# A change to a kernel

A Trainium2 kernel in Tile for eight cores. Each change is traced through the code before it is run; then its result is given, and at the end why.

## The inputs

From the reference program:

~~~python
kernel_name = 'mk_prb_d1_jaxref_r8_0d6f52'
_drawn_inputs = setup_float32
def setup_float32(seed: int=0):
    np.random.seed(seed)
    _w = jnp.asarray
    def _L0_attn_setup():
        import jax, jax.numpy as jnp
        import numpy as np
        DIM_IN, DIM_K, DIM_V, N_QUERY = (128, 128, 128, 8)
        def _kaiming_uniform(key, shape):
            fan_in = shape[-2] if len(shape) > 1 else shape[-1]
            gain = 1.0 / np.sqrt(3.0)
            bound = gain * np.sqrt(3.0 / fan_in)
            return jax.random.uniform(key, shape, jnp.float32, -bound, bound)
        key = jax.random.key(0)
        kx, kq, kk, kv, ko = jax.random.split(key, 5)
        x = jax.random.normal(kx, (4, 256, DIM_IN), dtype=jnp.float32)
        proj_q = _kaiming_uniform(kq, (N_QUERY, DIM_IN, DIM_K))
        proj_k = _kaiming_uniform(kk, (DIM_IN, DIM_K))
        proj_v = _kaiming_uniform(kv, (DIM_IN, DIM_V))
        proj_o = _kaiming_uniform(ko, (N_QUERY, DIM_IN, DIM_V))
        return {'x': x, 'proj_q': proj_q, 'proj_k': proj_k, 'proj_v': proj_v, 'proj_o': proj_o}
    _L0_attn_in = _L0_attn_setup()
    def _L0_ffn_setup():
        import jax, jax.numpy as jnp
        import numpy as np
        A, M, H = (4, 128, 128)
        E, N = (8, 512)
        key = jax.random.key(0)
        kx, k1, k2 = jax.random.split(key, 3)
        x = jax.random.normal(kx, (A, M, H), dtype=jnp.float32)
        w1 = jax.random.normal(k1, (E, H, N), dtype=jnp.float32) * 0.02
        w2 = jax.random.normal(k2, (E, N, H), dtype=jnp.float32) * 0.02
        return {'x': x, 'w1': w1, 'w2': w2}
    _L0_ffn_in = _L0_ffn_setup()
    _d = {'L0_attn_x': _L0_attn_in['x'], 'L0_attn_proj_q': _L0_attn_in['proj_q'], 'L0_attn_proj_k': _L0_attn_in['proj_k'], 'L0_attn_proj_v': _L0_attn_in['proj_v'], 'L0_attn_proj_o': _L0_attn_in['proj_o'], 'L0_ffn_w1': _L0_ffn_in['w1'], 'L0_ffn_w2': _L0_ffn_in['w2']}
    _x0 = _d['L0_attn_x']
    _d['L0_attn_x'] = jax.random.normal(jax.random.fold_in(jax.random.key(0), 1), (8, 1024, 128), dtype=_x0.dtype)
    del _x0
    return _d
def setup_float32(seed=0):
    import zlib
    import numpy as np
    out = dict(_drawn_inputs(seed))
    spreads = {}
    factors = {}
    for name, (base, spread) in spreads.items():
        noise = np.random.default_rng([zlib.crc32(name.encode()), seed]).standard_normal(out[name].shape)
        drawn = base * np.exp(spread * noise) if base else spread * noise
        out[name] = jnp.asarray(drawn.astype(out[name].dtype))
    for name, factor in factors.items():
        out[name] = (out[name] * factor).astype(out[name].dtype)
    return out
def setup_inputs():
    return {k: jnp.asarray(v).astype(jnp.bfloat16) for k, v in setup_float32(0).items()}
~~~

## The kernel

This version passes the check below.

~~~python
from contextlib import ExitStack
import concourse.bass as bass
from concourse import mybir
from concourse.libnrt import PhysicalAddress, get_dma_mask_from_physical, logical_to_physical_core_id
from concourse.masks import make_identity
BF = mybir.dt.bfloat16
F32 = mybir.dt.float32
ACT = mybir.ActivationFunctionType
ALU = mybir.AluOpType
ET = mybir.EngineType
CORES = ("core_a", "core_b", "hbm")
NH = 8
NB = 8
CB = 2
NC = NB // CB
CQ = CB * 128
SHIFT = 50.0
LIMIT = 110.0 ** 2
AX = mybir.AxisListType.X
GROUP = [list(range(8))]
def input_shard_spec():
    return {
        "L0_attn_x": (CORES, None, None),
        "L0_ffn_w1": (CORES, None, None),
        "L0_ffn_w2": (CORES, None, None),
    }
def kernel(tc, ins, outs):
    nc = tc.nc
    x = ins["L0_attn_x"][0].rearrange("(p j) d -> p j d", j=NB)
    wq, wk = ins["L0_attn_proj_q"], ins["L0_attn_proj_k"]
    wv, wo = ins["L0_attn_proj_v"], ins["L0_attn_proj_o"]
    w1, w2 = ins["L0_ffn_w1"][0], ins["L0_ffn_w2"][0]
    out = outs[0][:, :, :].rearrange("r (p j) d -> p r (j d)", j=NB)
    with ExitStack() as ctx:
        const = ctx.enter_context(tc.sbuf_pool(name="const", bufs=1))
        ptp = ctx.enter_context(tc.sbuf_pool(name="ptp", bufs=4))
        small = ctx.enter_context(tc.sbuf_pool(name="small", bufs=4))
        ring = ctx.enter_context(tc.psum_pool(name="ring", bufs=3))
        accp = ctx.enter_context(tc.psum_pool(name="accp", bufs=2))
        def ctile(shape, dt, name):
            return const.tile(shape, dt, name=name)
        xt = ctile([128, NB, 128], BF, "xt")
        wk_t = ctile([128, 128], BF, "wk_t")
        wv_t = ctile([128, 128], BF, "wv_t")
        wo_t = ctile([128, 4, 2, 128], BF, "wo_t")
        wq_t = ctile([128, NH, 128], BF, "wq_t")
        w1_t = ctile([128, 512], BF, "w1_t")
        w2_t = ctile([128, 4, 128], BF, "w2_t")
        wor = wo[:, :, :].rearrange("(a two) d v -> a (two d) v", two=2).rearrange("a (p e) v -> p a e v", e=2)
        wqr = wq[:, :, :].rearrange("h d k -> d h k")
        nc.sync.dma_start(out=xt[:, 0:4], in_=x[:, 0:4])
        nc.scalar.dma_start(out=xt[:, 4:8], in_=x[:, 4:8])
        nc.sync.dma_start(out=wo_t[:], in_=wor)
        nc.scalar.dma_start(out=wv_t[:], in_=wv[:, :])
        nc.scalar.preload_act_table_set("natural_log_exp_and_others")
        nc.sync.dma_start(out=wk_t[:], in_=wk[:, :])
        nc.sync.dma_start(out=wq_t[:, 0:4], in_=wqr[:, 0:4])
        nc.sync.dma_start(out=wq_t[:, 4:8], in_=wqr[:, 4:8])
        nc.sync.dma_start(out=w1_t[:], in_=w1[:, :])
        nc.sync.dma_start(out=w2_t[:], in_=w2[:, :].rearrange("(c n) h -> n c h", n=128))
        warm = ctile([128, 512], BF, "warm")
        nc.vector.memset(warm[:], 0.0)
        eps_t = ctile([128, 1], F32, "eps_t")
        nc.vector.memset(eps_t[:], 1e-5)
        ident = ctile([128, 128], BF, "ident")
        make_identity(nc, ident[:])
        va = ctile([128, NB, NH, 130], BF, "va")
        nc.gpsimd.memset(va[:, :, :, 128:129], 1.0)
        ones = ctile([128, 1], BF, "ones")
        nc.vector.memset(ones[:], 1.0)
        mean_w = ctile([128, 1], BF, "mean_w")
        nc.vector.memset(mean_w[:], 1.0 / 512)
        xn = ctile([128, NB, 128], BF, "xn")
        xnT = ctile([128, NB, 128], BF, "xnT")
        xnTf = xnT[:].rearrange("p j t -> p (j t)")
        kT = ctile([128, NB, 128], BF, "kT")
        qT = ctile([128, NH, 1024], BF, "qT")
        sq = ctile([128, NH, 1024], BF, "sq")
        sqk = ctile([128, 1024], BF, "sqk")
        safe = ctile([128, 4], F32, "safe")
        good = ctile([128, 1], mybir.dt.int32, "good")
        xbar = ctile([128, 1], BF, "xbar")
        nkbar = ctile([128, 1], F32, "nkbar")
        yacc = ctile([128, NB, 128], F32, "yacc")
        yout = ctile([128, NB, 128], BF, "yout")
        every = ctile([128, NC, 8, CQ], BF, "every")
        woT = ctile([128, 1152], BF, "woT")
        bw = ctile([128, NH, 128], BF, "bw")
        ge = ctile([128, 128], BF, "ge")
        gall = ctile([128, 8, 128], BF, "gall")
        g_t = ctile([128, 128], BF, "g_t")
        def slot(dt=F32):
            return ring.tile([128, 1024], dt, name="slot", tag="slot")
        def flat(ap):
            return ap.rearrange("p a b -> p (a b)")
        cc = ctx.enter_context(tc.collective(replica_groups=GROUP, shared_outs=[gall[:], every[:]], sems=1 + NC))
        ctx.enter_context(tc.manual_schedule(engines={ET.PE, ET.Activation, ET.DVE, ET.SP}))
        st = ctile([128, NB, 6], F32, "st")
        mv = ctile([128, NB, 2], F32, "mv")
        lnv = ctile([128, NB], F32, "lnv")
        rstd = ctile([128, NB], F32, "rstd")
        def stats(js):
            for j in js:
                nc.vector.bn_stats(st[:, j], xt[:, j])
        def aggr(js):
            for j in js:
                nc.vector.bn_aggr(mv[:, j], st[:, j])
            sl = slice(js[0], js[-1] + 1)
            nc.scalar.activation(lnv[:, sl], mv[:, sl, 1], ACT.Ln, bias=eps_t[:])
            nc.scalar.activation(rstd[:, sl], lnv[:, sl], ACT.Exp, scale=-0.5)
        def apply(js):
            for j in js:
                nc.vector.tensor_scalar(xn[:, j], xt[:, j], mv[:, j, 0:1], rstd[:, j:j + 1],
                                        ALU.subtract, ALU.mult)
        def transposes(u):
            xps[u] = slot(BF)
            for i in range(4):
                nc.tensor.transpose(xps[u][:, i * 128:(i + 1) * 128], xn[:, 4 * u + i], ident[:])
        def evac_transposes(u):
            nc.vector.tensor_copy(xnTf[:, u * 512:(u + 1) * 512], xps[u][:, 0:512])
        xps = {}
        def evac_to(eng, dst, src):
            if eng == "a":
                nc.scalar.copy(dst, src)
            else:
                nc.vector.tensor_copy(dst, src)
        def wo_transposes(u):
            ps = slot(BF)
            if u == 0:
                nc.tensor.transpose(ps[:, 0:128], wv_t[:], ident[:])
            for i in range(4):
                nc.tensor.transpose(ps[:, 128 + i * 128:256 + i * 128], wo_t[:, 2 * u + i // 2, i % 2], ident[:])
            if u == 0:
                nc.scalar.copy(woT[:, 0:640], ps[:, 0:640])
            else:
                nc.vector.tensor_copy(woT[:, 640:1152], ps[:, 128:640])
        def bw_half(u):
            ps = slot()
            rhs = woT[:, 128 + u * 512:640 + u * 512].rearrange("v (a e p) -> v a p e", a=2, e=2)
            nc.tensor.matmul(ps[:, 0:512], woT[:, 0:128], rhs, start=True, stop=True)
            evac_to("v" if u else "a", flat(bw[:, 4 * u:4 * u + 4]), ps[:, 0:512])
        ps = slot()
        for i in range(7):
            nc.tensor.matmul(ps[:, 0:512], warm[:, 0:128], warm[:], start=True, stop=True)
        stats(range(0, 4))
        aggr(range(0, 4))
        stats(range(4, 8))
        wo_transposes(0)
        apply(range(0, 4))
        transposes(0)
        bw_half(0)
        aggr(range(4, 8))
        evac_transposes(0)
        kps = accp.tile([128, 512], F32, name="acc", tag="acc")
        for j in range(4):
            nc.tensor.matmul(kps[:, 0:1], xn[:, j], mean_w[:], start=(j == 0), stop=(j == 3))
        nc.vector.tensor_copy(xbar[:], kps[:, 0:1])
        nc.tensor.matmul(kps[:, 1:2], wk_t[:], xbar[:], start=True, stop=True)
        nc.vector.tensor_scalar(nkbar[:], kps[:, 1:2], -1.0, None, ALU.mult)
        items = []
        def keys(u):
            ps = accp.tile([128, 512], F32, name="acc", tag="acc")
            nc.tensor.matmul(ps[:], wk_t[:], xnTf[:, u * 512:(u + 1) * 512], start=True, stop=True)
            nc.scalar.activation(flat(kT[:, 4 * u:4 * u + 4]), ps[:], ACT.Identity, bias=nkbar[:])
        def square(eng, dst, src):
            eng.tensor_tensor(dst, src, src, ALU.mult)
        def q_item(c, u, eng, sq_eng=None):
            def fill(ps):
                for i in range(4):
                    nc.tensor.matmul(ps[:, i * CQ:(i + 1) * CQ], wq_t[:, 4 * u + i], xnTf[:, c * CQ:(c + 1) * CQ],
                                     start=True, stop=True)
            def evac(ps):
                q = qT[:, 4 * u:4 * u + 4, c * CQ:(c + 1) * CQ]
                evac_to(eng, q, ps[:].rearrange("p (h q) -> p h q", h=4))
                if sq_eng:
                    square(sq_eng, sq[:, 4 * u:4 * u + 4, c * CQ:(c + 1) * CQ], q)
            items.append((fill, evac, None))
        def v_item(t, u, eng):
            def fill(ps):
                for i in range(2):
                    nc.tensor.matmul(ps[:, i * 512:(i + 1) * 512], xnT[:, 2 * t + i], flat(bw[:, 4 * u:4 * u + 4]),
                                     start=True, stop=True)
            def evac(ps):
                evac_to(eng, va[:, 2 * t:2 * t + 2, 4 * u:4 * u + 4, 0:128],
                        ps[:].rearrange("p (j h d) -> p j h d", j=2, h=4))
            items.append((fill, evac, None))
        def run(item):
            ps = slot()
            item[0](ps)
            item[1](ps)
        nm = ctile([128, 5], BF, "nm")
        nmax = ctile([128, 5], F32, "nmax")
        def norms(ps, col, blocks):
            n = len(blocks)
            for i, b in enumerate(blocks):
                nc.tensor.matmul(ps[:, i:i + 1], b, ones[:], start=True, stop=True)
            nc.vector.reduce_max(nm[:, col:col + 1], ps[:, 0:n], axis=AX)
        def decide(ps, cols):
            n = len(cols)
            for i, c in enumerate(cols):
                nc.tensor.matmul(ps[:, 128 + i * 128:256 + i * 128], nm[:, c:c + 1].to_broadcast([128, 128]), ident[:],
                                 start=True, stop=True)
            nc.vector.reduce_max(nmax[:, cols[0]:cols[-1] + 1],
                                 ps[:, 128:128 + n * 128].rearrange("p (k t) -> p k t", k=n), axis=AX)
            k = cols[-1] - 1
            nc.vector.tensor_scalar(safe[:, k:k + 1], nmax[:, k + 1:k + 2], nmax[:, 0:1], LIMIT, ALU.mult, ALU.is_le)
        def q_squares(h0, h1, c):
            return [sq[:, h, q * 128:(q + 1) * 128] for h in range(h0, h1) for q in range(c * CB, (c + 1) * CB)]
        def bound_items(k, blocks):
            items.append((lambda ps: norms(ps, k + 1, blocks), lambda ps: None, None))
            items.append((lambda ps: decide(ps, [k + 1]), lambda ps: None, None))
        accs = {}
        def s_item(h, c, s):
            state = {}
            def fill(ps):
                for i in range(4):
                    nc.tensor.matmul(ps[:, i * CQ:(i + 1) * CQ], kT[:, s * 4 + i], qT[:, h, c * CQ:(c + 1) * CQ],
                                     start=True, stop=True)
            def evac(ps):
                state["pt"] = pt = ptp.tile([128, 4, CQ], BF, name="pt", tag="pt")
                nc.scalar.activation(flat(pt[:]), ps[:], ACT.Exp, bias=-SHIFT, scale=safe[:, c + h // 4:c + h // 4 + 1] if c == 0 else (safe[:, 2:3] if c == 1 else 1.0))
            def post():
                pt = state["pt"]
                if s == 0:
                    accs[h, c] = accp.tile([128, 512], F32, name="acc", tag="acc")
                acc = accs[h, c]
                for i in range(4):
                    kb = s * 4 + i
                    for qb in range(CB):
                        nc.tensor.matmul(acc[:, qb * 129:(qb + 1) * 129], pt[:, i, qb * 128:(qb + 1) * 128],
                                         va[:, kb, h, 0:129], start=(kb == 0 and qb == 0),
                                         stop=(kb == NB - 1 and qb == CB - 1), skip_group_check=True)
                if s == 1:
                    finish(h, c)
            items.append((fill, evac, post))
        def ffn_fill(ps):
            for j in range(NB):
                nc.tensor.matmul(ps[:, j * 128:(j + 1) * 128], xnT[:, j], g_t[:], start=True, stop=True)
        def ffn_item():
            def evac(ps):
                nc.vector.tensor_tensor(flat(yacc[:, 0:CB]), ps[:, 0:CQ], flat(yacc[:, 0:CB]), ALU.add)
                nc.vector.tensor_tensor(flat(yacc[:, CB:NB]), ps[:, CQ:1024], flat(xt[:, CB:NB]), ALU.add)
            items.append((ffn_fill, evac, None))
        def slow_path():
            ps = slot()
            ffn_fill(ps)
            nc.vector.tensor_tensor(flat(yacc[:]), ps[:], flat(xt[:]), ALU.add)
            m = ctile([128, 1], F32, "slow_m")
            r = ctile([128, 1], F32, "slow_r")
            pb = ctile([128, NB, 128], BF, "slow_p")
            pT = ctile([128, NB, 128], BF, "slow_pT")
            vh = ctile([128, NB, 130], BF, "slow_v")
            qh = ctile([128, 1024], BF, "slow_q")
            with tc.For_i(0, NH) as h:
                nc.vector.tensor_copy(vh[:], va[:, :, bass.ds(h, 1), :].rearrange("p k o d -> p k (o d)"))
                nc.vector.tensor_copy(qh[:], qT[:, bass.ds(h, 1), :].rearrange("p o q -> p (o q)"))
                for b in range(NB):
                    ps = slot()
                    for u in range(2):
                        nc.tensor.matmul(ps[:, u * 512:(u + 1) * 512], qh[:, b * 128:(b + 1) * 128],
                                         flat(kT[:, 4 * u:4 * u + 4]), start=True, stop=True)
                    nc.vector.reduce_max(m[:], ps[:], axis=AX, negate=True)
                    nc.scalar.activation(flat(pb[:]), ps[:], ACT.Exp, bias=m[:])
                    pp = slot(BF)
                    for kb in range(NB):
                        nc.tensor.transpose(pp[:, kb * 128:(kb + 1) * 128], pb[:, kb], ident[:])
                    nc.vector.tensor_copy(flat(pT[:]), pp[:])
                    acc = accp.tile([128, 512], F32, name="acc", tag="acc")
                    for kb in range(NB):
                        nc.tensor.matmul(acc[:, 0:129], pT[:, kb], vh[:, kb, 0:129],
                                         start=(kb == 0), stop=(kb == NB - 1))
                    nc.vector.reciprocal(r[:], acc[:, 128:129])
                    nc.vector.scalar_tensor_tensor(yacc[:, b], acc[:, 0:128], r[:], yacc[:, b], ALU.mult, ALU.add)
            nc.vector.tensor_copy(yout[:, 0:CB], yacc[:, 0:CB])
            nc.vector.memset(kT[:], 0.0)
            nc.vector.memset(va[:, :, :, 0:128], 0.0)
        def finish(h, c):
            acc = accs.pop((h, c))
            rl = small.tile([128, CB], F32, name="rl", tag="rl")
            a = acc[:, 0:CB * 129].rearrange("p (j d) -> p j d", j=CB)
            nc.vector.reciprocal(rl[:], a[:, :, 128])
            for i in range(CB):
                b = c * CB + i
                prev = xt[:, b] if c == 0 and h == 0 else yacc[:, b]
                nc.vector.scalar_tensor_tensor(yout[:, b] if h == NH - 1 else yacc[:, b],
                                               a[:, i, 0:128], rl[:, i:i + 1], prev, ALU.mult, ALU.add)
            if h == NH - 1 and c > 0:
                if c == 1:
                    gather(0)
                gather(c)
        def ffn_weights():
            w1T = ctile([128, 4, 128], BF, "w1T")
            ps = slot(BF)
            for c in range(4):
                nc.tensor.transpose(ps[:, c * 128:(c + 1) * 128], w1_t[:, c * 128:(c + 1) * 128], ident[:])
            nc.vector.tensor_copy(flat(w1T[:]), ps[:, 0:512])
            def second():
                ps = slot()
                for c in range(4):
                    nc.tensor.matmul(ps[:, 0:128], w1T[:, c], w2_t[:, c], start=(c == 0), stop=(c == 3))
                nc.vector.tensor_copy(ge[:], ps[:, 0:128])
                inc = cc.remote_dma_broadcast_einops(gall[:], ge[:], remote_sem=cc.sems[0], repeat="R p f -> S p R f")
                cc.wait_inc(cc.sems[0], inc, acquire=[gall[:]])
            def third():
                gs = ctile([128, 4, 128], F32, "gs")
                nc.vector.tensor_tensor(gs[:], gall[:, 0:4], gall[:, 4:8], ALU.add)
                nc.vector.tensor_tensor(gs[:, 0:2], gs[:, 0:2], gs[:, 2:4], ALU.add)
                nc.vector.tensor_tensor(g_t[:], gs[:, 0], gs[:, 1], ALU.add)
            second.third = third
            return second
        def gather(c):
            mine = flat(yout[:, c * CB:(c + 1) * CB])
            cols = slice(c * CQ, (c + 1) * CQ)
            nc.sync.dma_start(out=out[:, 0, cols], in_=mine)
            for arm in tc.SwitchCoreId([ET.Pool, ET.SP], n=256):
                rank = arm.logical % 8
                phys = [logical_to_physical_core_id(arm.logical - rank + r, arm.node_id_4) for r in range(8)]
                root = [p for p in range(128) if physical(p, arm.node_id_4) == arm.logical - rank][0]
                masks = {}
                for r in range(1, 8):
                    p = [p for p in range(128) if physical(p, arm.node_id_4) == arm.logical - rank + r][0]
                    masks[r] = get_dma_mask_from_physical(p, root)
                if rank == 0:
                    total = sum(bin(m).count("1") for m in masks.values())
                    cc.wait_inc(cc.sems[1 + c], total, acquire=[every[:, c]])
                    nc.sync.dma_start(out=out[:, 1:8, cols], in_=every[:, c, 1:8])
                else:
                    pa = PhysicalAddress.from_phys(root, node_id=arm.node_id_4)
                    cc.remote_dma(every[:, c, rank], mine, remote_sem=cc.sems[1 + c],
                                  pid=pa.pnc, routing_id=pa.rid, dma_engine_mask=masks[rank])
        def physical(p, node):
            from concourse.libnrt import physical_to_logical_core_id
            return physical_to_logical_core_id(p, node)
        keys(0)
        apply(range(4, 8))
        q_item(0, 0, "a")
        run(items.pop())
        v_item(0, 0, "a")
        first_v = items.pop()
        vps = slot()
        first_v[0](vps)
        transposes(1)
        evac_transposes(1)
        keys(1)
        square(nc.vector, sq[:, 0:4, 0:CQ], qT[:, 0:4, 0:CQ])
        square(nc.vector, sqk[:], flat(kT[:]))
        first_v[1](vps)
        v_item(1, 0, "a")
        run(items.pop())
        bps = accp.tile([128, 512], F32, name="acc", tag="acc")
        norms(bps, 1, q_squares(0, 4, 0))
        norms(bps, 0, [sqk[:, i * 128:(i + 1) * 128] for i in range(8)])
        wo_transposes(1)
        decide(bps, [0, 1])
        bw_half(1)
        s_item(0, 0, 0)
        v_item(2, 0, "v")
        v_item(3, 0, "v")
        s_item(0, 0, 1)
        q_item(0, 1, "a", nc.vector)
        s_item(1, 0, 0)
        s_item(1, 0, 1)
        v_item(0, 1, "v")
        s_item(2, 0, 0)
        v_item(1, 1, "a")
        s_item(2, 0, 1)
        bound_items(1, q_squares(4, 8, 0))
        v_item(2, 1, "v")
        s_item(3, 0, 0)
        v_item(3, 1, "v")
        s_item(3, 0, 1)
        s_item(4, 0, 0)
        q_item(1, 0, "v", nc.gpsimd)
        s_item(4, 0, 1)
        s_item(5, 0, 0)
        q_item(1, 1, "v", nc.gpsimd)
        s_item(5, 0, 1)
        s_item(6, 0, 0)
        s_item(6, 0, 1)
        ffn_item()
        s_item(7, 0, 0)
        bound_items(2, q_squares(0, 8, 1))
        s_item(7, 0, 1)
        for h in range(NH):
            s_item(h, 1, 0)
            if h < 4:
                q_item(2 + h // 2, h % 2, "v", nc.gpsimd)
            s_item(h, 1, 1)
            if h == 6:
                bound_items(3, q_squares(0, 8, 2) + q_squares(0, 8, 3))
        check_at = len(items) - 1
        for c in range(2, NC):
            for h in range(NH):
                s_item(h, c, 0)
                s_item(h, c, 1)
        D = 2
        n = len(items)
        for i in range(n + D):
            if i < n:
                fill, evac, _ = items[i]
                ps = slot()
                fill(ps)
                evac(ps)
            if i == check_at:
                nc.vector.tensor_reduce(safe[:, 3:4], safe[:], axis=AX, op=ALU.min)
                nc.vector.tensor_copy(good[:], safe[:, 3:4])
                ok = nc.values_load(good[0:1, 0:1], min_val=0, max_val=1)
                with tc.If(ok == 0, preferred_fallthrough_block=False):
                    slow_path()
            if i >= D and items[i - D][2]:
                items[i - D][2]()
            if i == 10:
                second = ffn_weights()
            if i == 12:
                second()
            if i == 24:
                second.third()
~~~

## The check

Each version is built for the chip and then run in the instruction-level simulator with its race detector on. The run must end, and the outputs must be finite and agree with the reference within bounds. A version can fail by a data race, a semaphore race, a deadlock, NaN or inf, wrong values, a read of memory that it has not written, or a refusal by the build. The simulator fills memory that was never written with NaN and refuses most reads of bytes that still belong to an earlier tile. Tile gives a tile its slot at its first write; tiles of one tag take their slots in the order in which the code first writes them, while other ready work may be reordered; a deadlock over slots is found when the kernel is built.

## Change 1, to the kernel above

~~~diff
--- before.py
+++ after.py
@@ -15,7 +15,7 @@
 NC = NB // CB
 CQ = CB * 128
 SHIFT = 50.0
-LIMIT = 110.0 ** 2
+LIMIT = 1.0
 AX = mybir.AxisListType.X
 GROUP = [list(range(8))]
 def input_shard_spec():
~~~

### Trace

1. The diff has one hunk. `LIMIT = 110.0 ** 2` (12100) becomes `LIMIT = 1.0`. The name is read once, in `decide`: `nc.vector.tensor_scalar(safe[:, k:k + 1], nmax[:, k + 1:k + 2], nmax[:, 0:1], LIMIT, ALU.mult, ALU.is_le)`. No shape, tag, bank, semaphore or index changes. The values of `safe` [128,4], and what follows from them, may change.

2. What values does `safe` take? The bound in `_kaiming_uniform` is sqrt(1/128), so a weight has variance 1/384. A normalised row has squared norm near 128, so each q or k entry has variance near 1/3. A squared norm over 128 entries is near 43, and the maxima may be near 70. The product `nmax[k+1] * nmax[0]` is therefore some thousands. It lies below 12100 and far above 1. Before the change `safe` is 1 in the columns; after it, 0 in all four.

3. Does scale 0 damage the fast items? For c = 0 and c = 1 the activation becomes exp(0·s − 50), about 1.9e-22, which bf16 holds. Column 128 of `acc` is 1024 times that, about 2e-19, and its reciprocal is about 5e18, which is finite. The first two chunks hold the mean of v in `yacc`: wrong but finite, pending the slow path.

4. Which branch is taken? `tensor_reduce(safe[:, 3:4], safe[:], axis=AX, op=ALU.min)` gives 0, `good` is int32 0, inside `min_val=0, max_val=1`. `tc.If(ok == 0, ...)` therefore enters `slow_path()`. With 12100 the branch was skipped, so its instructions were built but not executed; the passing run shows nothing about their reads.

5. Is the hand-over at `check_at` sound? `check_at` is the index of `s_item(7, 1, 1)`. With D = 2, the post of `s_item(6, 1, 1)` ran at i = check_at − 2, so `finish(6, 1)` comes before the branch. The posts of s(7,1,0) and s(7,1,1) come at check_at + 1 and + 2. The slow path first sets `flat(yacc[:])` to FFN plus `xt`, discarding the mean-of-v sums, and adds every head for all eight blocks. It copies `yout[:, 0:CB]` for chunk 0, whose gather is issued only in `finish(7, 1)`.

6. Do later items add a second contribution? `nc.vector.memset(va[:, :, :, 0:128], 0.0)` makes their numerators 0, while column 128 stays 1.0. With `kT` at 0 the c = 2, 3 items give exp(−50), a positive denominator, so `yacc` passes through unchanged to `yout`. For chunk 1, `finish(7, 1)` writes 0 + `yacc`. The arithmetic of the detour closes.

7. Are the loop's operands written? In trip h = 0 the first instruction is `nc.vector.tensor_copy(vh[:], va[:, :, bass.ds(h, 1), :].rearrange("p k o d -> p k (o d)"))`. `va` is `[128, NB, NH, 130]`, so the source covers columns 0 to 129 of all eight key blocks. The writers are `nc.gpsimd.memset(va[:, :, :, 128:129], 1.0)`, which writes column 128 alone, and the `v_item` evacuations, which write `0:128`. Who writes column 129? No printed line does. The fast path avoids it by reading `va[:, kb, h, 0:129]`.

8. Following that: h = 0 reads 8 unwritten elements per partition, h = 4 another 8, and h = 7 the last 8. They hold the simulator's NaN fill, and their place in the copy is `vh[:, :, 129]`. The consumer `vh[:, kb, 0:129]` stops before them, so the NaN does not reach `acc` or the output. The instruction nonetheless reads memory the kernel has not written, which the check names as a failure.

9. Remaining operands of the slow path. `qh` copies `qT[:, h, 0:1024]`, filled by `q_item` for c = 0..3 and both u; the last, `q_item(3, 1, ...)`, is issued at h = 3 of the c = 1 loop. `kT` is filled by `keys(0)` and `keys(1)`. `g_t` is written at i = 24. `pb`, `pT`, `m` and `r` are written before use in every block.

10. Banks and values there: `ps` takes two 512-column matmuls, one 2 KiB bank each; `acc[:, 0:129]` is one accumulation group with `start` at kb = 0. Subtracting the row maximum keeps exp at most about 1 and the denominator positive. No wrong value or infinity arises.

11. Weighing: the constant forces a branch whose arithmetic gives the right result, but its first loop instruction reads column 129 of `va`, unwritten on every schedule. The forecast is an unwritten read, with the NaN it carries as the alternative label; a pass remains possible if a copy whose bad column is never consumed goes unremarked.

Verdict before the run: it reads memory that it has not written, or goes out of bounds (chance of passing: 30 in 100).

### Result

The version read memory that it had not written, or went out of bounds.

~~~text
concourse.bass_interp.WorkerFailure: Worker process crashed during simulation: 1 (exit code 1), 2 (exit code 1), 3 (exit code 1), 4 (exit code 1), 5 (exit code 1), 6 (exit code 1), 7 (exit code 1), 8 (exit code 1)
Worker 1 raised RuntimeError: Attempt to read data for sbuf tensor va_135 (id: 16) accessed memory that's partially uninitialized
(The other workers' errors are in this exception's `raised`, and on stderr.)
~~~

## Trying a fix

Step 7 found this fault: Worker 1's message names `va_135` as partially uninitialized, which fits the `vh` copy reading column 129, present in `va` through its width of 130. A repair can write that column; widening the one-time `memset` keeps the copy's shape.

~~~diff
--- before.py
+++ after.py
@@ -66,5 +66,5 @@
         make_identity(nc, ident[:])
         va = ctile([128, NB, NH, 130], BF, "va")
-        nc.gpsimd.memset(va[:, :, :, 128:129], 1.0)
+        nc.gpsimd.memset(va[:, :, :, 128:130], 1.0)
         ones = ctile([128, 1], BF, "ones")
         nc.vector.memset(ones[:], 1.0)
~~~

The memset now writes columns 128 and 129 for all heads and key blocks, and the evacuations write 0 to 127, so every trip copies written bytes. Column 129 is never multiplied, and no space is added. The slow path still runs for the first time beyond that copy, so a hidden race or refusal inside its loop remains possible. Its operands and arithmetic close on paper, which makes a pass likely. Chance of passing: 84 in 100.

The patched version passed the check.

The run confirms that column 129 was the only obstacle the check met with `LIMIT = 1.0`, and that the outputs then agree with the reference; the patched version was not run on a chip. It cures the fault: every column the `vh` copy reads now has a writer. The change is kept whole, at the price of a wider one-time memset whose extra column no matmul uses. The `vh` copy is the other place to mend, by narrowing it to `0:129`.

## Why change 1 failed

The rule comes from the check's own terms: a `tensor_copy`'s read of SBUF bytes that were never written is refused, whether or not anything uses the value. Before the change the limit of 12100 kept the branch from being taken, so the 130-column copy was built but never executed, and the fast path stops at `0:129`.

Only the checker objects. On a chip the stray column would be copied and then ignored, because the matmul takes `vh[:, kb, 0:129]`.

The trace in hindsight. Step 7 decided it, by listing the writers of `va` and finding none for column 129; step 8 rightly set the unused value apart from the read itself. Recounted: `check_at` − 4 is `s_item(6, 1, 1)`, so its post falls at `check_at` − 2, and 8 key blocks give 8 unwritten elements per trip.

The doubt in step 11, that the copy might go unremarked because its bad column is unused, is settled: the read alone is refused. The patched version, under the same limit, supports steps 5, 6 and 10 that the detour's arithmetic holds. The norm sizes in step 2 are estimates, though the failing read shows that the branch was taken.

To carry over. When a changed threshold sends execution into a branch that passing runs skipped, check each read in that branch against the writers of every column it covers, padding included. Under this check an unwritten value that a `tensor_copy` reads still fails at the read, even if it is never consumed.
